# A change to a kernel

A Trainium2 kernel in Tile. Each change is traced through the code before it is run; then its result is given, and at the end why.

## The inputs

The reference program's inputs, by name, type and shape:

~~~text
x: float32 [16, 1024, 128]
adj: float32 [16, 1024, 1024]
nodemask: int32 [16, 1024]
L0_gnn_W_self_w: float32 [128, 128]
L0_gnn_W_self_b: float32 [128]
L0_gnn_W_nb_w: float32 [128, 128]
L0_gnn_W_nb_b: float32 [128]
L0_gnn_A1_w: float32 [256, 128]
L0_gnn_A1_b: float32 [128]
L0_gnn_A2_w: float32 [128, 1]
L0_gnn_A2_b: float32 [1]
L1_gnn_Wr1: float32 [128, 128]
L1_gnn_Wx1: float32 [128, 128]
L1_gnn_b1: float32 [128]
L1_gnn_g1: float32 [128]
L1_gnn_be1: float32 [128]
L1_gnn_Wr2: float32 [128, 128]
L1_gnn_Wx2: float32 [128, 128]
L1_gnn_b2: float32 [128]
L1_gnn_g2: float32 [128]
L1_gnn_be2: float32 [128]
L1_gnn_Wr3: float32 [128, 128]
L1_gnn_Wx3: float32 [128, 128]
L1_gnn_b3: float32 [128]
L1_gnn_g3: float32 [128]
L1_gnn_be3: float32 [128]
L1_gnn_Wl: float32 [384, 128]
L1_gnn_bl: float32 [128]
L2_gnn_W: float32 [128, 128]
L2_gnn_b: float32 [128]
L3_gnn_B: float32 [128, 128]
~~~

## The kernel

This version passes the check below. Parts that the changes do not touch are left out, as marked.

~~~python
from contextlib import ExitStack
import numpy as np
import concourse.bass as bass
import concourse.tile as tile
from concourse import mybir
# ... lines 6 to 11 stand in the diff
U8 = mybir.dt.uint8
AF = mybir.ActivationFunctionType
ALU = mybir.AluOpType
AX = mybir.AxisListType
PSUM = bass.MemoryType.PSUM
DRAM = bass.MemoryType.DRAM
B, N, F = 16, 1024, 128
P = 128
T = N // P
LN_EPS = 1e-5
# ... lines 22 to 28 left out
    return bass.AP(tensor=ap.tensor, offset=ap.offset, ap=[[0, P], [1, n]])
class Consts:
    pass
def load_consts(nc, cp, t):
    c = Consts()
    c.ident = cp.tile([P, P], F32, name="ident")
# ... lines 35 to 39 left out
    c.half = cp.tile([P, T], F32, name="half")
    nc.gpsimd.memset(c.half, 0.5)
    return c
def layernorm_tail(nc, small, c, z, mv, out):
    ve = small.tile([P, T], F32, name="ve")
    nc.gpsimd.tensor_tensor(ve, mv[:, :, 1], c.eps, ALU.add)
    rstd = small.tile([P, T], F32, name="rstd")
    nc.gpsimd.tensor_tensor(rstd, ve, c.mhalf, ALU.pow)
    for it in range(T):
        nc.vector.tensor_scalar(
            out[:, it, :], z[:, it, :], mv[:, it, 0:1], rstd[:, it : it + 1],
            op0=ALU.subtract, op1=ALU.mult,
        )
def row_stats(nc, small, z, mv, n=P):
    st = small.tile([P, 6], F32, name="st")
    nc.vector.bn_stats(st[:n], z)
    nc.vector.bn_aggr(mv, st[:n])
# ... lines 57 to 59 left out
    mf = cp.tile([P, B * T], F32, name="mf")
    nc.vector.tensor_copy(mf, mask_i)
    return mf
NG, W, C = 10, 104, 128
# ... lines 64 to 69 stand in the diff
def weave(*threads):
    threads = [[g, n, 0] for g, n in threads if g is not None]
    while threads:
        t = min(threads, key=lambda x: x[2] / x[1])
        try:
            next(t[0])
# ... lines 76 to 81 stand in the diff
    upper = i[:, None] < i[None, :]
    rank = np.zeros((P, E), np.float16)
    rank[:W, :W] = upper[:W, :W] + EDGE * same[:W, :W]
    rank[:W, W] = 1
    arrays["k_rank"] = rank
    offs = np.zeros((P, P), np.float16)
    offs[:W] = upper[:W]
    arrays["k_offs"] = offs
    step = (same.astype(np.float16) - (i[:, None] == i[None, :] + 1)).astype(np.float16)
    step[:, W:] = 0
    arrays["k_step"] = step
    arrays["k_slot"] = np.ascontiguousarray(np.broadcast_to(i, (P, P)).astype(np.float16))
    arrays["k_slot_edge"] = np.ascontiguousarray(np.broadcast_to(i + EDGE, (P, P)).astype(np.float32))
    arrays["k_id"] = np.ascontiguousarray(np.broadcast_to(i[:W] + 1, (P, W)).astype(np.float16))
    arrays["k_id_col"] = (i[:, None] + 1).astype(np.float16)
@with_exitstack
def phase_att(ctx, tc, t, c, x1_d, x1T_d, mask_d, flags):
# ... lines 99 to 110 stand in the diff
        return w
    k_rank = load("k_rank", [P, E])
    k_offs = load("k_offs", [P, P])
    k_step = load("k_step", [P, P])
    k_slot = load("k_slot", [P, C])
    k_slot_edge = load("k_slot_edge", [P, C], F32)
    k_id = load("k_id", [P, W])
# ... lines 118 to 125 stand in the diff
        def weight(name, src, shape=[P, F]):
            w = wp.tile(shape, F32, name=name)
            nc.sync.dma_start(w, src)
            return w
        wsT = weight("wsT", t["wsT"])
# ... lines 131 to 142 stand in the diff
        nc.vector.tensor_copy(bs_all, bs.to_broadcast([P, P]))
        bn_all = wp.tile([P, P], F32, name="bn_all")
        nc.vector.tensor_copy(bn_all, bn.to_broadcast([P, P]))
        a1_b = weight("a1_b", row_broadcast(t["L0_gnn_A1_b"], F))
        row_s = weight("row_s", row_broadcast(t["L0_gnn_W_self_b"], F))
        row_n = weight("row_n", row_broadcast(t["L0_gnn_W_nb_b"], F))
# ... lines 149 to 263 stand in the diff
                pq[:, :m, :], k_offs[:W], cnt[:W, n0 : n0 + m].unsqueeze(2).to_broadcast([W, m, W]),
# ... lines 265 to 293 stand in the diff
            nc.vector.tensor_tensor(
# ... lines 295 to 427 stand in the diff
        nc.vector.tensor_reduce(flags[:, k : k + 1], s, AX.X, ALU.max)
def take(g, n):
    for _ in range(n):
        try:
            next(g)
        except StopIteration:
            return
        yield
KEEP = 10
ROUNDS = 5
HALF = B // 2
# ... lines 439 to 451 left out
def rolling(tasks, depth, lag):
    todo, active, ended = list(tasks), [], set()
# ... lines 454 to 468 left out
def phase_pattern(ctx, tc, t, c, mask_d, slots_d, keep, flags):
    nc = tc.nc
    cp = ctx.enter_context(tc.tile_pool(name="q_c", bufs=1))
    mp = ctx.enter_context(tc.tile_pool(name="q_m", bufs=3))
    wp = ctx.enter_context(tc.tile_pool(name="q_w", bufs=2))
    sm = ctx.enter_context(tc.tile_pool(name="q_s", bufs=4))
    lp = ctx.enter_context(tc.tile_pool(name="q_l", bufs=1))
    ps_s = ctx.enter_context(tc.tile_pool(name="q_ps", bufs=4, space=PSUM))
    ps_b = ctx.enter_context(tc.tile_pool(name="q_pb", bufs=2, space=PSUM))
    def load(name, shape, dtype=F16):
# ... lines 479 to 487 left out
    ones = run[:, P : 2 * P]
# ... lines 489 to 493 left out
    left = cp.tile([P, B, T], F32, name="left")
# ... lines 495 to 509 left out
        nc.tensor.matmul(pu, ones, upto, start=False, stop=True)
        slot = sm.tile([P, T], F16, name="slot")
        nc.vector.scalar_tensor_tensor(slot, pu, 1.0, chosen, op0=ALU.add, op1=ALU.mult)
        oh = wp.tile([P, T, P], F16, name="oh", bufs=3)
# ... lines 514 to 523 left out
        at = sm.tile([P, 3], F32, name="at")
# ... lines 525 to 534 left out
            junk = wp.tile([P, N], BF16, name="junk")
# ... lines 536 to 567 left out
        oh = slots(b, cand, upto)
        yield
        pc = ps_s.tile([P, P + 1], F32, name="pc", tag="ps")
# ... lines 571 to 575 left out
        rows = wp.tile([P, N], F32, name="rows")
# ... lines 577 to 581 left out
        pg = ps_b.tile([P, T, P], F32, name="pg", tag="pb")
# ... lines 583 to 603 left out
        junk = sm.tile([P, P], BF16, name="junk_e", bufs=2)
# ... lines 605 to 624 left out
        shape = [P, HALF, P]
        def tiny(name):
            return sm.tile([P, HALF], F32, name=name, bufs=3)
        def wide(name, dtype=F16):
# ... lines 629 to 657 left out
        nc.vector.scalar_tensor_tensor(up, rb, EDGE, rm, op0=ALU.is_ge, op1=ALU.is_gt)
        w1, w2 = tiny("w1"), tiny("w2")
        nc.vector.tensor_scalar(w1, h, EDGE, None, op0=ALU.add)
        nc.vector.scalar_tensor_tensor(w2, h, 2.0, big, op0=ALU.mult, op1=ALU.mult)
        nc.vector.tensor_scalar(w2, w2, EDGE, None, op0=ALU.add)
        py = ps_b.tile(shape, F32, name="py", tag="pb")
# ... lines 664 to 668 left out
        nc.vector.scalar_tensor_tensor(low, py, EDGE, y1, op0=ALU.is_ge, op1=ALU.mult)
# ... lines 670 to 679 left out
        own = wide("own")
# ... lines 681 to 727 left out
        oh = slots(B + b, lone, upto)
        yield
        pc = ps_s.tile([P, 1], F32, name="pc", tag="ps")
# ... lines 731 to 744 left out
    nc.vector.tensor_scalar(keep.lone, keep.lone, 1.0, None, op0=ALU.min)
# ... lines 746 to 759 left out
def phase_conv(ctx, tc, t, c, x1_d, x1T_d, slots_d, keep, uT_d, uT):
    nc = tc.nc
    wp = ctx.enter_context(tc.tile_pool(name="b_w", bufs=2))
    cp = ctx.enter_context(tc.tile_pool(name="b_c", bufs=1))
    small = ctx.enter_context(tc.tile_pool(name="b_s", bufs=4))
    ps_q = ctx.enter_context(tc.tile_pool(name="b_pq", bufs=2, space=PSUM))
# ... lines 766 to 770 left out
    nc.vector.tensor_scalar(valid, keep.node, 0.0, None, op0=ALU.is_gt)
# ... lines 772 to 799 left out
    for layer in (1, 2, 3):
# ... lines 801 to 803 left out
        bias = wp.tile([P, F], F32, name="bias")
# ... lines 805 to 813 left out
        H, Q, R, S = {}, {}, {}, {}
# ... lines 815 to 836 left out
            pq = ps_q.tile([P, T, F], F32, name="pq")
# ... lines 838 to 908 left out
        mv = small.tile([P, 2], F32, name="mv")
# ... lines 910 to 919 left out
        sc = small.tile([P, 2], F32, name="sc")
# ... lines 921 to 927 left out
        nc.vector.tensor_tensor(bn[:, 0:1], sc[:, 1:2], gb[:, 0:1], ALU.mult)
        nc.vector.tensor_tensor(sc[:, 0:1], mean[:, 0:1], bn[:, 0:1], ALU.mult)
        nc.vector.tensor_tensor(bn[:, 1:2], gb[:, 1:2], sc[:, 0:1], ALU.subtract)
# ... lines 931 to 933 left out
    for b0 in range(0, B, 2):
        extra(b0, (2,))
        if b0 < 4:
            for b in (b0, b0 + 1):
                store_slots(nc, x1_d, keep, b)
def store_slots(nc, x1_d, keep, b):
    for k in (b, B + b):
        nc.gpsimd.indirect_dma_start(
            x1_d[b], bass.IndirectOffsetOnAxis(ap=keep.row[:, k : k + 1], axis=0),
# ... lines 943 to 949 stand in the diff
    wp = ctx.enter_context(tc.tile_pool(name="e_w", bufs=2))
    small = ctx.enter_context(tc.tile_pool(name="e_s", bufs=4))
    ps_p = ctx.enter_context(tc.tile_pool(name="e_pp", bufs=2, space=PSUM))
    ps_g = ctx.enter_context(tc.tile_pool(name="e_pg", bufs=4, space=PSUM))
    ps_t = ctx.enter_context(tc.tile_pool(name="e_pt", bufs=2, space=PSUM))
# ... lines 955 to 961 left out
    for i in range(2):
        v = cp.tile([P, T, F + 1], F32, name=f"vals{i}")
        nc.vector.memset(v[:, :, F : F + 1], 1.0)
        vals.append(v)
    def turned(x):
        xT = wp.tile([P, N], F32, name="xT")
        for half in range(2):
            pt = ps_t.tile([P, 4, P], F32, name="pt")
            for j in range(4):
# ... lines 971 to 976 stand in the diff
        s.adj = ap.tile([P, T, N], F32, name="adj")
        nc.sync.dma_start(s.adj, t["adjT"][b].rearrange("(t p) i -> p t i", p=P))
        s.x = wp.tile([P, T, F], F32, name="x")
        nc.sync.dma_start(s.x, x1_d[b].rearrange("(t p) f -> p t f", p=P))
        h = []
        for l in range(2):
            hT = wp.tile([P, N], F32, name=f"h{l}", bufs=1)
# ... lines 984 to 989 stand in the diff
            pp = ps_p.tile([P, F], F32, name="pp")
            for l in range(3):
                nc.tensor.matmul(pp, h[l][:, at], keep.wl[:, l, :], start=l == 0, stop=l == 2)
# ... lines 993 to 995 left out
            row_stats(nc, small, s.x[:, it, :], mv[:, it, :])
        layernorm_tail(nc, small, c, s.x, mv, s.x)
    def layer2(b):
        s = S[b]
        xT = turned(s.x)
        v = vals[b % 2]
        for it in range(T):
            pp = ps_p.tile([P, F], F32, name="pp")
            nc.tensor.matmul(pp, xT[:, it * P : (it + 1) * P], w2, start=True, stop=True)
            nc.vector.tensor_tensor(v[:, it, :F], pp, b2, ALU.add)
        deg = small.tile([P, T], F32, name="deg")
        mv = small.tile([P, T, 2], F32, name="mv")
        for it in range(T):
            pg = ps_g.tile([P, F + 1], F32, name="pg")
# ... lines 1010 to 1023 left out
    def layer3(b):
        s = S[b]
        xT = turned(s.x)
# ... lines 1027 to 1031 left out
        mv = small.tile([P, T, 2], F32, name="mv")
        for it in range(T):
            pg = ps_g.tile([P, F + 1], F32, name="pg")
            for jt in range(T):
                nc.tensor.matmul(
                    pg[:, :F], s.adj[:, jt, it * P : (it + 1) * P], v[:, jt, :],
                    start=jt == 0, stop=jt == T - 1,
                )
            o = small.tile([P, F], F32, name="o", bufs=2)
            nc.vector.tensor_tensor(o, pg[:, :F], v[:, it, :], ALU.add)
# ... lines 1042 to 1044 left out
            row_stats(nc, small, s.x[:, it, :], mv[:, it, :])
        y = ys[b % 2]
        layernorm_tail(nc, small, c, s.x, mv, y)
        nc.gpsimd.dma_start(out[b].rearrange("(t p) f -> p t f", p=P), y)
    start(0)
    for b in range(B):
        layer2(b)
        if b + 4 < B:
            store_slots(nc, x1_d, keep, b + 4)
# ... lines 1054 to 1059 stand in the diff
    cp = ctx.enter_context(tc.tile_pool(name="a_c", bufs=1))
    lp = ctx.enter_context(tc.tile_pool(name="a_l", bufs=2))
    small = ctx.enter_context(tc.tile_pool(name="a_s", bufs=4))
    ps_sc = ctx.enter_context(tc.tile_pool(name="a_psc", bufs=2, space=PSUM))
    ps_a = ctx.enter_context(tc.tile_pool(name="a_pa", bufs=2, space=PSUM))
    def load(name, src, shape):
        w = cp.tile(shape, F32, name=name)
        nc.sync.dma_start(w, src)
# ... lines 1068 to 1071 left out
    w_nb = load("w_nb", t["L0_gnn_W_nb_w"], [P, F])
# ... lines 1073 to 1083 left out
    a1_b = load("a1_b", column(t["L0_gnn_A1_b"]), [P, 1])
# ... lines 1085 to 1091 left out
    def prepare(b):
        d = D[b] = Consts()
        xT = lp.tile([P, N], F32, name="xT", bufs=1)
        nc.sync.dma_start(xT, t["xT"][b])
        d.x = lp.tile([P, T, F], F32, name="x_rows")
# ... lines 1097 to 1100 left out
        for w, bias, w2, bias2, to in (
            (w_self, b_self, a1_i, a1_b, d.aT), (w_nb, b_nb, a1_j, None, d.cT)
        ):
# ... lines 1104 to 1106 left out
                pa = ps_a.tile([P, 512], F32, name="pa")
# ... lines 1108 to 1112 left out
                pa = ps_a.tile([P, 512], F32, name="pa")
# ... lines 1114 to 1121 left out
            pa = ps_a.tile([P, 2, 2 * F], F32, name="pa")
# ... lines 1123 to 1129 left out
        d.mv = lp.tile([P, T, 2], F32, name="mv_rows")
# ... lines 1131 to 1138 left out
        nc.vector.tensor_reduce(nmax, sc, AX.X, ALU.max, negate=True)
# ... lines 1140 to 1142 left out
        nc.scalar.activation(e, sc, AF.Exp, bias=nmax, accum_out=total)
# ... lines 1144 to 1147 left out
        for half in range(2):
            pa = ps_a.tile([P, 4, P], F32, name="pa")
# ... lines 1150 to 1157 left out
        pa = ps_a.tile([P, 512], F32, name="pa")
        for jt in range(T):
            nc.tensor.matmul(pa[:, :F], eT[:, jt, :], d.h[:, jt, F:], start=jt == 0, stop=jt == T - 1)
        yield
        h = small.tile([P, F], F32, name="h_new", bufs=2)
# ... lines 1163 to 1173 left out
        xT1 = lp.tile([P, T, P], F32, name="x1T", tag="eT")
        for half in range(2):
            pa = ps_a.tile([P, 4, P], F32, name="pa")
# ... lines 1177 to 1181 left out
    for _ in prepare(0):
# ... lines 1183 to 1198 left out
            sc = ps_sc.tile([P, N], F32, name="sc")
# ... lines 1200 to 1221 left out
        for _ in g:
            pass
@with_exitstack
def phase_dil(ctx, tc, t, c, R_d, RT_d):
    nc = tc.nc
    cp = ctx.enter_context(tc.tile_pool(name="d_c", bufs=1))
    dp = ctx.enter_context(tc.tile_pool(name="d_d", bufs=2))
# ... lines 1229 to 1241 left out
    ones = cp.tile([P, 1], F32, name="ones")
# ... lines 1243 to 1249 left out
    S = {}
    def build_rows(k, r0):
        if r0 == 0:
            S[k] = dp.tile([P, P, P], U8, name="S")
        ld = dp.tile([P, AC, P], F32, name="adj_seg")
# ... lines 1255 to 1262 left out
        ld = dp.tile([P, CH, P], U8, name="rt_seg")
# ... lines 1264 to 1268 left out
        rows = S[k][:n, r0 : r0 + CH, :]
# ... lines 1270 to 1338 left out
    for _ in dilation():
# ... lines 1340 to 1343 left out
    cp = ctx.enter_context(tc.tile_pool(name="b_c", bufs=1))
    ap = ctx.enter_context(tc.tile_pool(name="b_a", bufs=2))
    wp = ctx.enter_context(tc.tile_pool(name="b_w", bufs=2))
    small = ctx.enter_context(tc.tile_pool(name="b_s", bufs=4))
    ps_p = ctx.enter_context(tc.tile_pool(name="b_pp", bufs=2, space=PSUM))
    ps_g = ctx.enter_context(tc.tile_pool(name="b_pg", bufs=4, space=PSUM))
# ... lines 1350 to 1362 left out
        bias = wp.tile([P, F], F32, name="bias")
# ... lines 1364 to 1410 left out
                pg = ps_g.tile([P, F + 1], F32, name="pg")
# ... lines 1412 to 1423 left out
                junk = small.tile([P, F], F32, name="junk", bufs=2)
# ... lines 1425 to 1437 left out
        mv = small.tile([P, 2], F32, name="mv")
# ... lines 1439 to 1442 left out
        sc = small.tile([P, 2], F32, name="sc")
# ... lines 1444 to 1449 left out
def phase_c(ctx, tc, t, c, x1_d, hT_d, uT, bn, ys, out):
    nc = tc.nc
    cp = ctx.enter_context(tc.tile_pool(name="c_c", bufs=1))
    ap = ctx.enter_context(tc.tile_pool(name="c_a", bufs=2))
    wp = ctx.enter_context(tc.tile_pool(name="c_w", bufs=2))
    small = ctx.enter_context(tc.tile_pool(name="c_s", bufs=4))
    ps_p = ctx.enter_context(tc.tile_pool(name="c_pp", bufs=2, space=PSUM))
    ps_g = ctx.enter_context(tc.tile_pool(name="c_pg", bufs=4, space=PSUM))
# ... lines 1458 to 1475 left out
        xT = wp.tile([P, N], F32, name="xT")
        for half in range(2):
# ... lines 1478 to 1482 left out
    S = {}
    def start(b):
        s = S[b] = Consts()
        s.adj = ap.tile([P, T, N], F32, name="adj")
# ... lines 1487 to 1499 left out
        mv = small.tile([P, T, 2], F32, name="mv")
# ... lines 1501 to 1516 left out
        xT = turned(s.x)
# ... lines 1518 to 1523 left out
        mv = small.tile([P, T, 2], F32, name="mv")
        for it in range(T):
            pg = ps_g.tile([P, F + 1], F32, name="pg")
# ... lines 1527 to 1542 left out
        xT = turned(s.x)
# ... lines 1544 to 1548 left out
        mv = small.tile([P, T, 2], F32, name="mv")
        for it in range(T):
            pg = ps_g.tile([P, F + 1], F32, name="pg")
# ... lines 1552 to 1571 left out
def general(tc, t, c, x1_d, x1T_d, hT_d, ys, out):
    with tc.tile_pool(name="g_dram", bufs=1, space=DRAM) as dram:
# ... lines 1574 to 1578 left out
        with tc.tile_pool(name="g_uT", bufs=1) as up:
            uT = up.tile([P, B * N], F32, name="g_uT")
# ... lines 1581 to 1584 left out
def kernel_body(ctx: ExitStack, tc: tile.TileContext, t, out):
    nc = tc.nc
    dram = ctx.enter_context(tc.tile_pool(name="dram", bufs=1, space=DRAM))
    cp = ctx.enter_context(tc.tile_pool(name="const", bufs=1))
    c = load_consts(nc, cp, t)
    x1_d = [dram.tile([N, F], F32, name=f"x1_d{b}") for b in range(B)]
    x1T_d = dram.tile([B, F, N], F32, name="x1T_d")
    mask_d = dram.tile([B, N, N], F16, name="mask_d")
    slots_d = dram.tile([P, B, P], F32, name="slots_d")
    hT_d = [dram.tile([B, F, N], F32, name=f"hT_d{l}") for l in range(2)]
    keep = Consts()
    keep.index = cp.tile([P, 2 * B], I32, name="keep_index")
    keep.inner = cp.tile([P, 2 * B], I32, name="keep_inner")
    keep.row = cp.tile([P, 2 * B], I32, name="keep_row")
    keep.node = cp.tile([P, 2 * B], F32, name="keep_node")
    keep.lone = cp.tile([P, B], F32, name="keep_lone")
    keep.plain = cp.tile([P, B, T], F16, name="keep_plain")
    keep.bn = [cp.tile([P, 2], F32, name=f"keep_bn{l}") for l in range(3)]
    flags = cp.tile([P, FLAGS], F32, name="flags")
    nc.vector.memset(flags, 0.0)
    phase_att(tc, t, c, x1_d, x1T_d, mask_d, flags)
# ... lines 1606 to 1619 stand in the diff
    nc = tc.nc
    with tc.tile_pool(name="f_s", bufs=1) as fp, tc.tile_pool(name="f_p", bufs=1, space=PSUM) as pp:
        any_row = fp.tile([P, 1], F32, name="any_row")
        nc.vector.tensor_reduce(any_row, flags, AX.X, ALU.max)
        ones = fp.tile([P, 1], F32, name="flag_ones")
        nc.vector.memset(ones, 1.0)
        rows = pp.tile([1, 1], F32, name="flag_rows")
        nc.tensor.matmul(rows, any_row, ones, start=True, stop=True)
        flag = fp.tile([1, 1], I32, name="flag")
        nc.vector.tensor_copy(flag, rows)
        return nc.values_load(flag, min_val=0, max_val=P)
def kernel(**inputs):
    import concourse.bacc as _bacc
    from concourse.bass_utils import run_bass_kernel_spmd as _run
# ... lines 1634 to 1665 left out
~~~

## The check

Each version is built for the chip and then run in the instruction-level simulator with its race detector on. The run must end, and the outputs must be finite and agree with the reference within bounds. A version can fail by a data race, a semaphore race, a deadlock, NaN or inf, wrong values, a read of memory that it has not written, or a refusal by the build. The simulator fills memory that was never written with NaN and refuses most reads of bytes that still belong to an earlier tile. Tile gives a tile its slot at its first write; tiles of one tag take their slots in the order in which the code first writes them, while other ready work may be reordered; a deadlock over slots is found when the kernel is built.

## Change 1, to the kernel above

~~~diff
--- before.py
+++ after.py
@@ -6,6 +6,7 @@
 from concourse._compat import with_exitstack
 from concourse.masks import make_identity
 F32 = mybir.dt.float32
+F32R = mybir.dt.float32r
 BF16 = mybir.dt.bfloat16
 F16 = mybir.dt.float16
 I32 = mybir.dt.int32
@@ -64,6 +65,9 @@
 NP = NG * W
 E = W + 1
 LAST = N - (NG - 1) * W
+BANDS = NG // 2
+UNITS = NG + 1
+CHUNKS = ((0, 4), (4, 8), (8, 11))
 EDGE = 256.0
 SCORE_MAX = 60.0
 FLAGS = 11
@@ -76,6 +80,8 @@
             t[2] += 1
         except StopIteration:
             threads.remove(t)
+def band(r):
+    return [(i, j) for i in (r, NG - 1 - r) for j in range(i, NG)]
 def constants(arrays):
     i = np.arange(P)
     same = i[:, None] == i[None, :]
@@ -99,12 +105,10 @@
     nc = tc.nc
     cp = ctx.enter_context(tc.tile_pool(name="t_c", bufs=1))
     lp = ctx.enter_context(tc.tile_pool(name="t_l", bufs=2))
-    oh = ctx.enter_context(tc.tile_pool(name="t_o", bufs=1))
     sm = ctx.enter_context(tc.tile_pool(name="t_s", bufs=4))
-    ps_w = ctx.enter_context(tc.tile_pool(name="t_pw", bufs=3, space=PSUM))
-    ps_g = ctx.enter_context(tc.tile_pool(name="t_pg", bufs=3, space=PSUM))
+    ps_w = ctx.enter_context(tc.tile_pool(name="t_pw", bufs=2, space=PSUM))
+    ps_g = ctx.enter_context(tc.tile_pool(name="t_pg", bufs=2, space=PSUM))
     ps_a = ctx.enter_context(tc.tile_pool(name="t_pa", bufs=1, space=PSUM))
-    ps_i = ctx.enter_context(tc.tile_pool(name="t_pi", bufs=1, space=PSUM))
     def load(name, shape, dtype=F16):
         w = cp.tile(shape, dtype, name=name)
         nc.sync.dma_start(w, t[name])
@@ -118,8 +122,12 @@
     k_id_col = load("k_id_col", [P, 1])
     off_diag = cp.tile([P, W], F16, name="off_diag")
     nc.vector.tensor_scalar(off_diag, c.ident[:, :W], 0.0, None, op0=ALU.is_equal)
+    zeros = cp.tile([P, 3 * (F + 1)], BF16, name="zeros")
+    nc.vector.memset(zeros, 0.0)
+    ones = cp.tile([P, W], BF16, name="ones_w")
+    nc.vector.memset(ones, 1.0)
     w_all = cp.tile([P, 4 * F], F32, name="w_all")
-    bias = cp.tile([P, 4 * F], F32, name="bias")
+    bias3 = cp.tile([P, 4 * F], BF16, name="bias3")
     w_a2 = cp.tile([P, F], F32, name="w_a2")
     nc.sync.dma_start(w_a2, row_broadcast(t["L0_gnn_A2_w"], F))
     with tc.tile_pool(name="t_w", bufs=1) as wp:
@@ -131,12 +139,12 @@
         wnT = weight("wnT", t["wnT"])
         a1_i = weight("a1_i", t["L0_gnn_A1_w"][0:F, :])
         a1_j = weight("a1_j", t["L0_gnn_A1_w"][F : 2 * F, :])
-        nc.sync.dma_start(w_all[:, 2 * F : 3 * F], t["L0_gnn_W_nb_w"])
+        nc.sync.dma_start(w_all[:, :F], t["L0_gnn_W_nb_w"])
         nc.sync.dma_start(w_all[:, 3 * F :], t["L0_gnn_W_self_w"])
         pw = ps_w.tile([P, 512], F32, name="pw")
         nc.tensor.matmul(pw[:, :F], wsT, a1_i, start=True, stop=True)
         nc.tensor.matmul(pw[:, F : 2 * F], wnT, a1_j, start=True, stop=True)
-        nc.scalar.copy(w_all[:, : 2 * F], pw[:, : 2 * F])
+        nc.scalar.copy(w_all[:, F : 3 * F], pw[:, : 2 * F])
         bs = weight("bs", t["L0_gnn_W_self_b"].rearrange("(p o) -> p o", o=1), [P, 1])
         bn = weight("bn", t["L0_gnn_W_nb_b"].rearrange("(p o) -> p o", o=1), [P, 1])
         bs_all = wp.tile([P, P], F32, name="bs_all")
@@ -149,115 +157,116 @@
         pw = ps_w.tile([P, 512], F32, name="pw")
         nc.tensor.matmul(pw[:, :F], bs_all, a1_i, start=True, stop=False)
         nc.tensor.matmul(pw[:, :F], bn_all, a1_j, start=False, stop=True)
-        nc.vector.memset(bias[:, F : 3 * F], 0.0)
-        nc.vector.tensor_tensor(bias[:, :F], pw[:, :F], a1_b, ALU.add)
+        bias = wp.tile([P, 4 * F], F32, name="bias")
+        nc.vector.memset(bias, 0.0)
+        nc.vector.tensor_tensor(bias[:, F : 2 * F], pw[:, :F], a1_b, ALU.add)
         nc.vector.tensor_tensor(bias[:, 3 * F :], row_s, row_n, ALU.add)
+        rows = wp.tile([P, 4 * F], F32, name="rows")
+        part = wp.tile([P, 4 * F], BF16, name="part")
+        for k in range(3):
+            nc.vector.tensor_copy(part, bias)
+            nc.vector.tensor_tensor(bias, bias, part, ALU.subtract)
+            if k == 0:
+                nc.vector.tensor_scalar(rows, part, c.ident[:, 0:1], None, op0=ALU.mult)
+            else:
+                nc.vector.scalar_tensor_tensor(
+                    rows, part, c.ident[:, k : k + 1], rows, op0=ALU.mult, op1=ALU.add
+                )
+        nc.vector.tensor_copy(bias3, rows)
     MT = [cp.tile([P, NG, (NG - 1) * W + P], F16, name=f"mask{i}") for i in range(2)]
     for m in MT:
         nc.gpsimd.memset(m, 0.0)
-    ld_last = cp.tile([P, N], F32, name="ld_last")
-    nc.gpsimd.memset(ld_last, 0.0)
-    QS = [cp.tile([P, NG, C], F16, name=f"qs{i}") for i in range(2)]
+    QS = [cp.tile([P, UNITS, C], F16, name=f"qs{i}") for i in range(2)]
     for q in QS:
         nc.gpsimd.memset(q, 0.0)
-    HG = [cp.tile([P, NG, F + 1], F32, name=f"hg{i}") for i in range(2)]
+    HG = [cp.tile([P, 4, 2, F + 1], F32, name=f"hg{i}") for i in range(3)]
+    for g in HG:
+        nc.gpsimd.memset(g, 1.0)
     self_edge = cp.tile([P, B, NG], F32, name="self_edge")
     nc.sync.dma_start(self_edge, t["adj_diag"])
     nc.vector.tensor_scalar(self_edge, self_edge, 0.0, None, op0=ALU.is_gt)
-    seen_neg = cp.tile([P, B * NG], F32, name="seen_neg")
-    seen_one_way = cp.tile([P, B * NG], F32, name="seen_one_way")
+    seen_one_way = cp.tile([P, B * BANDS, 2], F32, name="seen_one_way")
     seen_total = cp.tile([P, B], F32, name="seen_total")
     seen_score = cp.tile([P, B], F32, name="seen_score")
     seen_self = cp.tile([P, B * NG], F32, name="seen_self")
     seen_z = cp.tile([P, B * NG], F32, name="seen_z")
-    for s in (seen_neg, seen_one_way, seen_total, seen_score, seen_self):
+    for s in (seen_one_way, seen_total, seen_score, seen_self):
         nc.vector.memset(s, 0.0)
     nc.vector.memset(seen_z, 1.0)
     S = {}
+    PA = [ps_a.tile([P, 3, F + 1], F32, name=f"pa{k}") for k in range(4)]
+    def clear(k):
+        nc.tensor.matmul(
+            PA[k][:W].rearrange("p a f -> p (a f)"), zeros[:, :W], zeros, start=True, stop=True,
+            skip_group_check=True,
+        )
     def masks(b):
         mt = MT[b % 2]
         for s in range(NG):
             n = W if s < NG - 1 else LAST
-            ld = lp.tile([P, N], F32, name="ld") if s < NG - 1 else ld_last
+            ld = lp.tile([P, N], F32, name="ld")
             nc.sync.dma_start(ld[:n], t["adjT"][b, s * W : s * W + n, :])
-            nc.gpsimd.tensor_scalar(mt[:W, s, :N], ld[:W], 0.0, None, op0=ALU.is_gt)
-            junk = lp.tile([P, N], BF16, name="neg", bufs=1)
-            k = b * NG + s
-            nc.scalar.activation(
-                junk[:W], ld[:W], AF.Relu, scale=-1.0, accum_out=seen_neg[:W, k : k + 1]
-            )
-            yield
-            d = mt[:W, s, s * W : (s + 1) * W]
-            nc.gpsimd.tensor_tensor(d, d, off_diag[:W], ALU.mult)
+            nc.gpsimd.tensor_scalar(mt[:n, s, :N], ld[:n], 0.0, None, op0=ALU.is_gt)
+            d = mt[:n, s, s * W : (s + 1) * W]
+            nc.gpsimd.tensor_tensor(d, d, off_diag[:n], ALU.mult)
             nc.sync.dma_start(mask_d[b, s * W : s * W + n, :], mt[:n, s, :N])
             yield
     def projections(b):
         d = S[b] = Consts()
-        d.xT = lp.tile([P, NP], F32, name="xT")
-        nc.sync.dma_start(d.xT, t["xTp"][b])
-        d.x = lp.tile([P, NG, F], F32, name="x_rows")
-        nc.sync.dma_start(d.x[:W], t["xp"][b].rearrange("(s p) f -> p s f", p=W))
-        d.ch = lp.tile([P, NG, 3, 2 * F], BF16, name="ch")
-        d.mv = lp.tile([P, NG, 2], F32, name="mv")
-        d.sc = lp.tile([P, NG * NG], F32, name="sc")
-        d.off = lp.tile([P, NG * NG], F32, name="off")
+        xT = lp.tile([P, NP], F32, name="xT", bufs=1)
+        nc.sync.dma_start(xT, t["xTp"][b])
+        d.parts = {}
+        d.hs = lp.tile([P, NG, F], F32, name="hs")
+        d.sc = lp.tile([P, BANDS * UNITS * 2], F32, name="sc")
+        nc.vector.memset(d.sc, 0.0)
+        d.off = lp.tile([P, BANDS * UNITS], F32, name="off")
         nc.vector.memset(d.off, 0.0)
-        yield
-        for s in range(NG):
+        for s in (*range(4, NG), *range(4)):
             pw = ps_w.tile([P, 512], F32, name="pw")
-            pc = pw[:W, : 2 * F]
-            nc.tensor.matmul(pc, d.xT[:, s * W : (s + 1) * W], w_all[:, F : 3 * F], start=True, stop=True)
-            split(pc, d.ch[:W, s], 2 * F)
-            yield
-    def split(src, parts, n, on_vector=True):
-        rest = sm.tile([P, n], F32, name=f"rest{n}", bufs=2)
-        r = rest[:W]
-        nc.scalar.copy(parts[:, 0, :], src)
-        eng = nc.vector if on_vector else nc.gpsimd
-        eng.tensor_tensor(r, src, parts[:, 0, :], ALU.subtract)
-        nc.gpsimd.tensor_copy(parts[:, 1, :], r)
-        nc.gpsimd.tensor_tensor(parts[:, 2, :], r, parts[:, 1, :], ALU.subtract)
+            nc.tensor.matmul(pw[:W], xT[:, s * W : (s + 1) * W], w_all, start=True, stop=False)
+            nc.tensor.matmul(pw[:W], ones, bias3, start=False, stop=True)
+            hi = d.parts[s] = lp.tile([P, 2, 3 * F], F32R, name=f"parts{s}", bufs=1 if s < 4 else 2)
+            nc.scalar.copy(hi[:W, 0, :], pw[:W, : 3 * F])
+            nc.vector.tensor_tensor(hi[:W, 1, :], pw[:W, : 3 * F], hi[:W, 0, :], ALU.subtract)
+            nc.scalar.copy(d.hs[:W, s, :], pw[:W, 3 * F :])
+            z = sm.tile([P, F], F32, name="z_self", bufs=2)
+            nc.scalar.copy(z[:W], pw[:W, 2 * F : 3 * F])
+            yield
+            nc.vector.tensor_tensor(z[:W], pw[:W, F : 2 * F], z[:W], ALU.add)
+            k = b * NG + s
+            nc.vector.scalar_tensor_tensor(
+                z[:W], z[:W], 0.0, w_a2[:W], op0=ALU.max, op1=ALU.mult, accum_out=seen_self[:W, k : k + 1]
+            )
+            yield
     OH = {}
-    def blocks(b, i):
+    def blocks(b, r):
         d = S[b]
-        k = b * NG + i
-        nb = NG - i
-        at = slice(i * W, i * W + P)
+        mt = MT[b % 2]
+        todo = band(r)
+        k = b * BANDS + r
         pw = ps_w.tile([P, 512], F32, name="pw")
-        nc.tensor.matmul(pw[:W], d.xT[:, i * W : (i + 1) * W], w_all, start=True, stop=True)
-        rows = sm.tile([P, 4, F], F32, name="rows", bufs=3)
-        nc.vector.tensor_tensor(rows[:W].rearrange("p a f -> p (a f)"), pw[:W], bias[:W], ALU.add)
-        a3 = sm.tile([P, 3, F], BF16, name="a3", bufs=3)
-        split(rows[:W, 0, :], a3[:W], F, on_vector=False)
-        d.rows, d.a3 = {**getattr(d, "rows", {}), i: rows}, {**getattr(d, "a3", {}), i: a3}
-        z = sm.tile([P, F], F32, name="z_self", bufs=2)
-        nc.gpsimd.tensor_tensor(z[:W], rows[:W, 0, :], rows[:W, 1, :], ALU.add)
-        nc.vector.scalar_tensor_tensor(
-            z[:W], z[:W], 0.0, w_a2[:W], op0=ALU.max, op1=ALU.mult, accum_out=seen_self[:W, k : k + 1]
-        )
-        yield
-        mt = MT[b % 2]
-        pw = ps_w.tile([P, 512], F32, name="pw")
-        for n in range(nb):
-            nc.tensor.matmul(pw[:, n : n + 1], mt[:W, i + n, at], k_rank[:W, W : W + 1], start=True, stop=True)
-        cnt = sm.tile([P, NG], F16, name="cnt", bufs=2)
-        nc.scalar.copy(cnt[:W, :nb], pw[:W, :nb])
-        yield
-        nc.tensor.matmul(pw[:, 16 : 16 + nb], k_offs[:W], cnt[:W, :nb], start=True, stop=True)
-        off = d.off[:E, i * NG + i : i * NG + NG]
-        nc.scalar.copy(off, pw[:E, 16 : 16 + nb])
-        yield
-        g = sm.tile([P, NG, C], F16, name="g", bufs=2)
+        for n, (i, j) in enumerate(todo):
+            nc.tensor.matmul(
+                pw[:, n : n + 1], mt[:W, j, i * W : i * W + P], k_rank[:W, W : W + 1], start=True, stop=True
+            )
+        cnt = sm.tile([P, UNITS], F16, name="cnt", bufs=2)
+        nc.scalar.copy(cnt[:W], pw[:W, :UNITS])
+        yield
+        nc.tensor.matmul(pw[:, 16 : 16 + UNITS], k_offs[:W], cnt[:W], start=True, stop=True)
+        off = d.off[:E, r * UNITS : (r + 1) * UNITS]
+        nc.scalar.copy(off, pw[:E, 16 : 16 + UNITS])
+        yield
+        g = sm.tile([P, UNITS, C], F16, name="g", bufs=1)
         nc.vector.tensor_tensor(
-            g[:E, :nb, :],
-            k_slot[:E].unsqueeze(1).to_broadcast([E, nb, C]),
-            off.unsqueeze(2).to_broadcast([E, nb, C]),
+            g[:E],
+            k_slot[:E].unsqueeze(1).to_broadcast([E, UNITS, C]),
+            off.unsqueeze(2).to_broadcast([E, UNITS, C]),
             ALU.is_ge,
         )
         yield
         q = QS[k % 2]
-        for n0 in range(0, nb, 4):
-            m = min(4, nb - n0)
+        for n0 in range(0, UNITS, 4):
+            m = min(4, UNITS - n0)
             pw = ps_w.tile([P, 512], F32, name="pw")
             pq = pw[:, : 4 * W].rearrange("p (n w) -> p n w", w=W)
             nc.tensor.matmul(
@@ -265,29 +274,34 @@
                 start=True, stop=False,
             )
             for n in range(m):
+                i, j = todo[n0 + n]
                 nc.tensor.matmul(
-                    pq[:, n, :], mt[:W, i + n0 + n, at], k_rank[:W, :W], start=False, stop=n == m - 1
+                    pq[:, n, :], mt[:W, j, i * W : i * W + P], k_rank[:W, :W], start=False, stop=n == m - 1
                 )
             nc.scalar.copy(q[:W, n0 : n0 + m, :W], pq[:W, :m, :])
             yield
-        junk = sm.tile([P, NG, W], BF16, name="one_way", bufs=1)
-        nc.vector.scalar_tensor_tensor(
-            junk[:W, :nb, :], q[:W, :nb, :W], EDGE,
-            mt[:W, i, i * W : NP].rearrange("p (n w) -> p n w", w=W),
-            op0=ALU.is_ge, op1=ALU.not_equal, accum_out=seen_one_way[:W, k : k + 1],
-        )
-        yield
-        o = OH[b, i] = oh.tile([P, nb, 2, C], BF16, name=f"oh{i}", bufs=2 if i < 3 else 1)
-        for n0 in range(0, nb, 4):
-            m = min(4, nb - n0)
+        at = 0
+        for half, i in enumerate((r, NG - 1 - r)):
+            nb = NG - i
+            junk = sm.tile([P, NG, W], BF16, name="one_way", bufs=1)
+            nc.vector.scalar_tensor_tensor(
+                junk[:W, :nb, :], q[:W, at : at + nb, :W], EDGE,
+                mt[:W, i, i * W : NP].rearrange("p (n w) -> p n w", w=W),
+                op0=ALU.is_ge, op1=ALU.not_equal, accum_out=seen_one_way[:W, k, half : half + 1],
+            )
+            at += nb
+            yield
+        o = sm.tile([P, UNITS, 2, C], BF16, name="oh_b", bufs=1)
+        wide = OH[b, r] = Consts()
+        wide.ends = lp.tile([P, UNITS, 2, C], F32R, name="oh")
+        for n0 in range(0, UNITS, 4):
+            m = min(4, UNITS - n0)
             pw = ps_w.tile([P, 4, C], F32, name="pw")
-            nc.tensor.matmul(
-                pw[:, :m, :], k_step[:E], g[:E, n0 : n0 + m, :], start=True, stop=True
-            )
+            nc.tensor.matmul(pw[:, :m, :], k_step[:E], g[:E, n0 : n0 + m, :], start=True, stop=True)
             nc.scalar.copy(o[:W, n0 : n0 + m, 0, :], pw[:W, :m, :])
             yield
-        for n0 in range(0, nb, 4):
-            m = min(4, nb - n0)
+        for n0 in range(0, UNITS, 4):
+            m = min(4, UNITS - n0)
             pw = ps_w.tile([P, 4, C], F32, name="pw")
             for n in range(m):
                 nc.tensor.matmul(pw[:, n, :], q[:W, n0 + n, :], o[:W, n0 + n, 0, :], start=True, stop=True)
@@ -295,133 +309,194 @@
                 o[:W, n0 : n0 + m, 1, :], pw[:W, :m, :],
                 k_slot_edge[:W].unsqueeze(1).to_broadcast([W, m, C]), ALU.is_equal,
             )
-            yield
-    def ends(b, i, j):
-        if j >= i:
-            o = OH[b, i]
-            return o[:W, j - i, 0, :], o[:W, j - i, 1, :]
-        o = OH[b, j]
-        return o[:W, i - j, 1, :], o[:W, i - j, 0, :]
-    G = {}
-    def gather(b, i):
+            nc.scalar.copy(wide.ends[:W, n0 : n0 + m], o[:W, n0 : n0 + m])
+            yield
+        pw = ps_w.tile([P, 512], F32, name="pw")
+        for n in range(UNITS):
+            for e in range(2):
+                nc.tensor.matmul(
+                    pw[:, 2 * n + e : 2 * n + e + 1], o[:W, n, e, :], k_id_col[:W], start=True, stop=True
+                )
+            if n % 4 == 3:
+                yield
+        wide.ids = sm.tile([P, 2 * UNITS], F32, name="ids", bufs=3)
+        nc.scalar.copy(wide.ids, pw[:, : 2 * UNITS])
+        yield
+    def reversed_parts(x):
+        return bass.AP(
+            tensor=x.tensor, offset=x.offset + 2 * F, ap=[list(x.ap[0]), [-F, 3], [1, F]]
+        )
+    count = [0]
+    def gather(b, r, lo, hi):
         d = S[b]
-        a3 = d.a3[i]
-        hg = HG[(b * NG + i) % 2]
-        ids = ps_i.tile([P, NG], F32, name="ids")
-        for j0 in range(0, NG, 2):
-            pg = ps_g.tile([P, 2, 2 * F], F32, name="pg")
-            for n in range(2):
-                j = j0 + n
-                own, other = ends(b, i, j)
-                for p in range(3):
-                    nc.tensor.matmul(pg[:, n, :], other, d.ch[:W, j, p, :], start=p == 0, stop=False)
-                for p in range(3):
-                    nc.tensor.matmul(pg[:, n, :F], own, a3[:W, p, :], start=False, stop=p == 2)
-                nc.tensor.matmul(ids[:, j : j + 1], own, k_id_col[:W], start=True, stop=True)
-            for n in range(2):
-                at = i * NG + j0 + n
+        wide = OH[b, r]
+        todo = band(r)
+        hg = HG[count[0] % 3]
+        count[0] += 1
+        ends = []
+        for u in range(lo, hi):
+            i, j = todo[u]
+            own, other = wide.ends[:W, u, 0, :], wide.ends[:W, u, 1, :]
+            pg = ps_g.tile([P, 4, F], F32, name="pg")
+            flat = pg.rearrange("p a f -> p (a f)")
+            for p in range(2):
+                nc.tensor.matmul(
+                    flat[:, : 3 * F], own, d.parts[i][:W, p, :], start=p == 0, stop=False,
+                    skip_group_check=True,
+                )
+            for p in range(2):
+                nc.tensor.matmul(
+                    pg[:, 1:, :], other, reversed_parts(d.parts[j][:W, p, :]), start=False, stop=p == 1,
+                    skip_group_check=True,
+                )
+            at = (r * UNITS + u) * 2
+            for e in range(2 if j > i else 1):
                 junk = sm.tile([P, F], F32, name="junk", bufs=2)
                 nc.vector.scalar_tensor_tensor(
-                    junk, pg[:, n, :F], 0.0, w_a2, op0=ALU.max, op1=ALU.mult,
-                    accum_out=d.sc[:, at : at + 1],
-                )
-            at = i * NG + j0
-            nc.scalar.activation(hg[:, j0 : j0 + 2, F], d.sc[:, at : at + 2], AF.Exp)
-            for n in range(2):
-                nc.scalar.activation(
-                    hg[:, j0 + n, :F], pg[:, n, F:], AF.Copy, scale=hg[:, j0 + n, F : F + 1]
-                )
-            yield
-        es = sm.tile([P, 1], F32, name="es", bufs=2)
-        k = b * NG + i
-        nc.scalar.activation(es[:W], seen_self[:W, k : k + 1], AF.Exp)
-        idc = sm.tile([P, NG], F16, name="idc", bufs=2)
-        nc.scalar.copy(idc, ids)
-        G[b, i] = (hg, es, idc)
-        yield
-    def finish(b, i):
+                    junk, pg[:, 1 + e, :], 0.0, w_a2, op0=ALU.max, op1=ALU.mult,
+                    accum_out=d.sc[:, at + e : at + e + 1],
+                )
+            nc.scalar.copy(hg[:, u - lo, :, :F], pg[:, 0:4:3, :])
+            yield
+        at = (r * UNITS + lo) * 2
+        ex = sm.tile([P, 8], F32, name="ex", bufs=3)
+        nc.scalar.activation(ex[:, : 2 * (hi - lo)], d.sc[:, at : at + 2 * (hi - lo)], AF.Exp)
+        G[b, r, lo] = hg, ex
+        yield
+    G = {}
+    def scatter(b, r, lo, hi):
+        wide = OH[b, r]
+        hg, ex = G.pop((b, r, lo))
+        todo = band(r)
+        for u in range(lo, hi):
+            i, j = todo[u]
+            we = sm.tile([P, 2, W], F32, name="we", bufs=5)
+            for e in range(2 if j > i else 1):
+                eng = (nc.vector, nc.gpsimd)[e]
+                k = 2 * (u - lo) + e
+                eng.tensor_scalar(
+                    we[:, e, :], k_id, wide.ids[:, 2 * u + e : 2 * u + e + 1], ex[:, k : k + 1],
+                    op0=ALU.is_equal, op1=ALU.mult,
+                )
+            for e, s in enumerate((i, j)[: 2 if j > i else 1]):
+                nc.tensor.matmul(
+                    PA[s // 3][:W, s % 3, :], we[:, e, :], hg[:, u - lo, 1 - e, :], start=False, stop=True,
+                    skip_group_check=True,
+                )
+            yield
+        if hi == UNITS:
+            OH.pop((b, r))
+    def collect(b):
         d = S[b]
-        k = b * NG + i
-        hg, es, idc = G.pop((b, i))
-        rows = d.rows.pop(i)
-        d.a3.pop(i)
-        nc.gpsimd.tensor_tensor(es[:W], es[:W], self_edge[:W, b, i : i + 1], ALU.mult)
-        we = sm.tile([P, NG, W], F32, name="we", bufs=2)
-        pa = ps_a.tile([P, F + 1], F32, name="pa")
-        for j0 in (0, 5):
-            nc.vector.tensor_tensor(
-                we[:, j0 : j0 + 5, :], k_id.unsqueeze(1).to_broadcast([P, 5, W]),
-                idc[:, j0 : j0 + 5].unsqueeze(2).to_broadcast([P, 5, W]), ALU.is_equal,
-            )
-            yield
-        for j in range(NG):
-            nc.tensor.matmul(pa[:W], we[:, j, :], hg[:, j, :], start=j == 0, stop=j == NG - 1)
-            if j % 2:
+        d.sums = lp.tile([P, NG, F + 1], F32, name="sums", bufs=1)
+        for k in range(4):
+            n = 3 if k < 3 else 1
+            nc.scalar.copy(d.sums[:W, 3 * k : 3 * k + n, :], PA[k][:W, :n, :])
+            if b + 1 < B:
+                clear(k)
+    def finish(b):
+        d = S.pop(b)
+        x = lp.tile([P, NG, F], F32, name="x_rows", bufs=1)
+        nc.sync.dma_start(x[:W], t["xp"][b].rearrange("(s p) f -> p s f", p=W))
+        es = sm.tile([P, NG], F32, name="es", bufs=2)
+        k = slice(b * NG, (b + 1) * NG)
+        nc.scalar.activation(es[:W], seen_self[:W, k], AF.Exp)
+        nc.gpsimd.tensor_tensor(es[:W], es[:W], self_edge[:W, b, :], ALU.mult)
+        nc.vector.tensor_reduce(seen_total[:, b : b + 1], d.off, AX.X, ALU.max)
+        nc.vector.tensor_reduce(seen_score[:, b : b + 1], d.sc, AX.X, ALU.max)
+        own = lp.tile([P, NG, F], F32, name="own", bufs=1)
+        for s in range(NG):
+            nc.gpsimd.tensor_tensor(own[:W, s, :], d.parts[s][:W, 0, :F], d.parts[s][:W, 1, :F], ALU.add)
+            if s % 2:
                 yield
-        z = seen_z[:W, k : k + 1]
-        nc.vector.tensor_tensor(z, pa[:W, F:], es[:W], ALU.add)
-        rz = sm.tile([P, 1], F32, name="rz")
-        nc.vector.reciprocal(rz[:W], z)
-        h = sm.tile([P, F], F32, name="h_new", bufs=2)
-        nc.vector.scalar_tensor_tensor(h[:W], rows[:W, 2, :], es[:W], pa[:W, :F], op0=ALU.mult, op1=ALU.add)
-        yield
-        nc.vector.scalar_tensor_tensor(h[:W], h[:W], rz[:W], rows[:W, 3, :], op0=ALU.mult, op1=ALU.add)
-        nc.vector.scalar_tensor_tensor(d.x[:W, i, :], h[:W], 0.0, d.x[:W, i, :], op0=ALU.max, op1=ALU.add)
-        row_stats(nc, sm, d.x[:W, i, :], d.mv[:W, i, :], W)
-        yield
-        if i < NG - 1:
-            return
-        nc.vector.tensor_reduce(seen_total[:, b : b + 1], d.off, AX.X, ALU.max)
-        nc.vector.tensor_reduce(
-            seen_score[:, b : b + 1], d.sc, AX.X, ALU.max
-        )
+        nc.vector.tensor_tensor(seen_z[:W, k], d.sums[:W, :, F], es[:W], ALU.add)
+        rz = sm.tile([P, NG], F32, name="rz", bufs=2)
+        nc.vector.reciprocal(rz[:W], seen_z[:W, k])
+        yield
+        mv = sm.tile([P, NG, 2], F32, name="mv", bufs=2)
+        for s0 in range(0, NG, 5):
+            s = slice(s0, s0 + 5)
+            shape = [W, 5, F]
+            h = own[:W, s, :]
+            nc.gpsimd.tensor_tensor(h, h, es[:W, s].unsqueeze(2).to_broadcast(shape), ALU.mult)
+            nc.gpsimd.tensor_tensor(h, h, d.sums[:W, s, :F], ALU.add)
+            yield
+            nc.vector.tensor_tensor(h, h, rz[:W, s].unsqueeze(2).to_broadcast(shape), ALU.mult)
+            yield
+            nc.vector.tensor_tensor(h, h, d.hs[:W, s, :], ALU.add)
+            yield
+            nc.vector.scalar_tensor_tensor(x[:W, s, :], h, 0.0, x[:W, s, :], op0=ALU.max, op1=ALU.add)
+            yield
+            for g in range(s0, s0 + 5):
+                row_stats(nc, sm, x[:W, g, :], mv[:W, g, :], W)
+                if g % 2:
+                    yield
         ve = sm.tile([P, NG], F32, name="ve", bufs=2)
-        nc.gpsimd.tensor_scalar(ve[:W], d.mv[:W, :, 1], LN_EPS, None, op0=ALU.add)
+        nc.gpsimd.tensor_scalar(ve[:W], mv[:W, :, 1], LN_EPS, None, op0=ALU.add)
         rstd = sm.tile([P, NG], F32, name="rstd", bufs=2)
         nc.gpsimd.tensor_tensor(rstd[:W], ve[:W], c.mhalf[:W, 0:1].to_broadcast([W, NG]), ALU.pow)
         yield
         for s in range(NG):
             nc.vector.tensor_scalar(
-                d.x[:W, s, :], d.x[:W, s, :], d.mv[:W, s, 0:1], rstd[:W, s : s + 1],
+                x[:W, s, :], x[:W, s, :], mv[:W, s, 0:1], rstd[:W, s : s + 1],
                 op0=ALU.subtract, op1=ALU.mult,
             )
             if s % 3 == 2:
                 yield
         m = (NG - 1) * W
-        nc.gpsimd.dma_start(x1_d[b][:m].rearrange("(s p) f -> p s f", p=W), d.x[:W, : NG - 1, :])
-        nc.gpsimd.dma_start(x1_d[b][m:], d.x[:LAST, NG - 1, :])
-        x1T = lp.tile([P, NP], F32, name="x1T", tag="xT")
+        nc.gpsimd.dma_start(x1_d[b][:m].rearrange("(s p) f -> p s f", p=W), x[:W, : NG - 1, :])
+        nc.gpsimd.dma_start(x1_d[b][m:], x[:LAST, NG - 1, :])
         for s0 in range(0, NG, 4):
             m = min(4, NG - s0)
             pw = ps_w.tile([P, 512], F32, name="pw")
             for s in range(m):
-                nc.tensor.transpose(pw[:, s * W : (s + 1) * W], d.x[:W, s0 + s, :], c.ident[:W, :W])
-            nc.scalar.copy(x1T[:, s0 * W : (s0 + m) * W], pw[:, : m * W])
-            yield
-        nc.gpsimd.dma_start(x1T_d[b], x1T[:, :N])
-    def rest(g):
-        yield from g
-    weave((masks(0), 1), (projections(0), 1))
+                nc.tensor.transpose(pw[:, s * W : (s + 1) * W], x[:W, s0 + s, :], c.ident[:W, :W])
+            x1T = lp.tile([P, 4 * W], F32, name="x1T")
+            nc.scalar.copy(x1T[:, : m * W], pw[:, : m * W])
+            n = min(N - s0 * W, m * W)
+            nc.gpsimd.dma_start(x1T_d[b][:, s0 * W : s0 * W + n], x1T[:, :n])
+            yield
+    for k in range(4):
+        clear(k)
+    weave((masks(0), 1), (projections(0), 2))
     weave((blocks(0, 0), 1))
-    todo = [(b, i) for b in range(B) for i in range(NG)]
-    side = None
-    for k, (b, i) in enumerate(todo):
-        if i == 0 and b + 1 < B:
-            side = (x for g in (masks(b + 1), projections(b + 1)) for x in g)
-        threads = [(gather(b, i), 6)]
-        if k + 1 < len(todo):
-            if i == NG - 1:
-                for _ in side:
+    todo = [(b, r, *ch) for b in range(B) for r in range(BANDS) for ch in CHUNKS]
+    PER = BANDS * len(CHUNKS)
+    fin = nxt = None
+    for k, (b, r, lo, hi) in enumerate(todo):
+        at = k % PER
+        if at == 0 and b + 1 < B:
+            side, parts = masks(b + 1), projections(b + 1)
+        if lo == 0 and k + 3 < len(todo):
+            nxt = blocks(*todo[k + 3][:2])
+        threads = [(gather(b, r, lo, hi), hi - lo + 1)]
+        if k:
+            threads.append((scatter(*todo[k - 1]), todo[k - 1][3] - todo[k - 1][2]))
+        if b + 1 < B:
+            if at < 12:
+                threads.append((take(side, 1), 1))
+            if at >= 2:
+                threads.append((take(parts, 2), 2))
+        if nxt is not None:
+            threads.append((take(nxt, 7 if lo < 8 else 99), 7))
+        if fin is not None:
+            threads.append((take(fin, 4), 4))
+        weave(*threads)
+        if k and at == 0:
+            if fin is not None:
+                for _ in fin:
                     pass
-            threads.append((blocks(*todo[k + 1]), 4 + 3 * ((NG - todo[k + 1][1] + 3) // 4)))
-        if k:
-            threads.append((finish(*todo[k - 1]), 13))
-        if side is not None:
-            threads.append((take(side, 4), 4))
-        weave(*threads)
-    weave((finish(*todo[-1]), 13))
+            collect(b - 1)
+            fin = finish(b - 1)
+    weave((scatter(*todo[-1]), 1))
+    if fin is not None:
+        for _ in fin:
+            pass
+    collect(B - 1)
+    for _ in finish(B - 1):
+        pass
     for k, (s, limit, op) in enumerate((
-        (seen_neg, 0.0, ALU.is_gt), (seen_one_way, 0.0, ALU.is_gt), (seen_total, float(C), ALU.is_gt),
+        (seen_one_way.rearrange("p a b -> p (a b)"), 0.0, ALU.is_gt), (seen_total, float(C), ALU.is_gt),
         (seen_score, SCORE_MAX, ALU.is_gt), (seen_self, SCORE_MAX, ALU.is_gt), (seen_z, 1e-20, ALU.is_lt),
     )):
         nc.vector.tensor_scalar(s, s, limit, None, op0=op)
@@ -943,7 +1018,7 @@
             keep.xs[:, k, :], None, bounds_check=N - 1, oob_is_err=False,
         )
 @with_exitstack
-def phase_end(ctx, tc, t, c, x1_d, keep, uT_d, uT, ys, out):
+def phase_end(ctx, tc, t, c, x1_d, keep, uT_d, uT, ys, out, flags):
     nc = tc.nc
     ap = ctx.enter_context(tc.tile_pool(name="e_a", bufs=2))
     cp = ctx.enter_context(tc.tile_pool(name="e_c", bufs=1))
@@ -971,6 +1046,7 @@
                 nc.tensor.transpose(pt[:, j, :], x[:, half * 4 + j, :], c.ident)
             nc.scalar.copy(xT[:, half * 512 : half * 512 + 512], pt.rearrange("p t i -> p (t i)"))
         return xT
+    seen_neg = cp.tile([P, B * T], F32, name="seen_neg")
     S = {}
     def start(b):
         s = S[b] = Consts()
@@ -984,6 +1060,12 @@
             nc.sync.dma_start(hT, uT_d[l][b])
             h.append(hT)
         h.append(uT[:, b * N : (b + 1) * N])
+        for jt in range(T):
+            junk = wp.tile([P, N], BF16, name="neg", bufs=1)
+            k = b * T + jt
+            nc.scalar.activation(
+                junk, s.adj[:, jt, :], AF.Relu, scale=-1.0, accum_out=seen_neg[:, k : k + 1]
+            )
         mv = small.tile([P, T, 2], F32, name="mv")
         for it in range(T):
             at = slice(it * P, (it + 1) * P)
@@ -1054,6 +1136,8 @@
         if b + 1 < B:
             start(b + 1)
         layer3(b)
+    nc.vector.tensor_scalar(seen_neg, seen_neg, 0.0, None, op0=ALU.is_gt)
+    nc.vector.tensor_reduce(flags[:, 5:6], seen_neg, AX.X, ALU.max)
 @with_exitstack
 def phase_dense(ctx, tc, t, c, x1_d, x1T_d):
     nc = tc.nc
@@ -1606,14 +1690,14 @@
     with tc.tile_pool(name="late", bufs=1) as lp:
         ys = [lp.tile([P, T, F], F32, name=f"y{i}") for i in range(2)]
         phase_pattern(tc, t, c, mask_d, slots_d, keep, flags)
-        special = read_flags(tc, flags)
         with tc.tile_pool(name="uT", bufs=1) as up:
             uT = up.tile([P, B * N], F32, name="uT")
             keep.xs = up.tile([P, 2 * B, F], F32, name="keep_xs")
             keep.wl = up.tile([P, 3, F], F32, name="keep_wl")
             keep.bl = up.tile([P, F], F32, name="keep_bl")
             phase_conv(tc, t, c, x1_d, x1T_d, slots_d, keep, hT_d, uT)
-            phase_end(tc, t, c, x1_d, keep, hT_d, uT, ys, out)
+            phase_end(tc, t, c, x1_d, keep, hT_d, uT, ys, out, flags)
+        special = read_flags(tc, flags)
         with tc.If(special > 0):
             general(tc, t, c, x1_d, x1T_d, hT_d, ys, out)
 def read_flags(tc, flags):
~~~

### Trace

1. The diff in order.
 - Names: adds `F32R`, `BANDS=5`, `UNITS=11`, `CHUNKS` and `band(r)`.
 - Pools of `phase_att`: drops `t_o` and `t_pi`; `t_pw` and `t_pg` go to 2 buffers; `t_pa` now holds four named tiles.
 - Constants: `zeros`, `ones`, `bias3`; `w_all` columns are reordered; `bias` becomes three bf16 rows.
 - Buffers: `QS` gets 11 units, `HG` becomes three `[P,4,2,F+1]`, `seen_neg` leaves, `PA`/`clear` arrive.
 - `masks` writes only `[:n]` rows; `projections` writes `parts{s}` in F32R, with one slot for s<4.
 - `blocks` works per band; `gather`, `scatter`, `collect`, `finish` and the driver are new.
 - `phase_end` computes `seen_neg` into `flags[:, 5:6]`; `read_flags` moves after it.

2. PSUM. `t_pw` takes 2 banks, `t_pg` 2, and `pa0`..`pa3` 4, so 8 in all. `PA` is 3·129·4 = 1548 bytes and `pg` is 4·128·4 = 2048, each within one bank. The count fits.

3. Bands. r=0 gives i=0 (10 units) and i=9 (1); r=2 gives 8+3; r=4 gives 6+5. All are 11, so `UNITS` and the chunks of 4, 4 and 3 agree. The one-way test uses `q[:W, at : at + nb]` with `at` advanced by `nb`, against `mt[:W, i, i * W : NP]`, which has nb·104 columns.

4. Masks. Does the last segment read unwritten rows now that `ld_last` is gone? n=88 and every access is `ld[:n]` or `mt[:n]`; rows 88..103 of `mt` keep the earlier memset. Columns 1024..1063 are never rewritten. Closed.

5. Bias. Every partition of `bias` holds the same row. Part k is masked with `c.ident[:, k : k + 1]`, so partition k alone keeps it. `ones` times `bias3` sums rows 0, 1, 2 and thus restores the bias. It joins the fp32 product with `start=False` on the same 104 partitions and 512 columns, so the bits are set and it adds.

6. Is the accumulation in `pg` right? `w_all` order is neighbour, a, c, self. The `own` matmul with `start=p == 0` clears the bank and fills slots 0..2 with h_i, a_i, c_i. The reversed pattern starts at 2F with step -F and gives c_j, a_j, h_j to slots 1..3. Slots 1 and 2 have set bits and add; slot 3 has clear bits and overwrites on p=0, then adds. The PSUM page of the Trainium skill states this per-column behaviour. Scores are a_i+c_j and c_i+a_j; `pg[:, 0:4:3, :]` gives h_i and h_j. `scatter` sends `hg[..., 1 - e, :]` to `(i, j)[e]`, the opposite endpoint. Correct.

7. `PA` is written with `start=False` by `scatter`. `clear` writes zeros with `start=True` over 387 columns of 104 partitions, setting the bits on all four quadrants. Every later target `PA[s // 3][:W, s % 3, :]` lies inside; s=9 is bank 3, slot 0. At k=15 the weave issues the last scatter of batch 0, then `collect(0)` copies and clears, and batch 1 scatters only from k=16. Tile orders the copy and the clear on those tiles. `PA` rows 104..127 are never read.

8. Unwritten reads. `HG` is all ones at first and only `:F` is rewritten, so the weight-sum column survives. `d.sc` is zeroed, so the skipped e=1 column of a diagonal unit gives exp(0), unused. Empty slots have id 0 while `k_id` starts at 1. `q` is zeroed beyond W. `ids` gets 22 columns from `o[:W, n, e, :]` with 128 output partitions. `hs`, `parts` and `ends` are read at `[:W]` only. Closed.

9. Operands. Both sides of the new `pg` matmuls are F32R, and their producers write F32R tiles. DVE instructions take one PSUM input each: `z` is first copied to SBUF. GpSimd reads `k_id`, `ids`, `ex`, `parts` and `sums`, all SBUF; `pg` is read by DVE and ScalarE only. How the builder treats a hand-made `bass.AP` on a tile is not printed; its offsets stay inside the row.

10. Driver. `masks` yields 10 times and is taken in at=0..11. `projections` yields 20 times, two per step in at=2..11. `blocks(b+1, 0)` starts at at=12, after both. `blocks` yields 17 times: 7, 7, then the rest under 99 before the next band's gather. `G` is filled a step before `scatter` pops it; `OH` is popped after the last chunk.

11. Can `parts0` with one slot deadlock? `parts0(b+1)` is written at at=8 of batch b, but `finish(b)` reads `d.parts[0](b)` later in the code. The write must wait for that read. The read is `own[:W, s, :]` on GpSimd, needing only `parts0(b)` and the slot of `own`; it does not need `collect(b)`. That slot is released when `finish(b-1)` ends its h lines, which need batch b-1 sums, `es`, `rz`, `hs` and `x`, whose slot waits for `finish(b-2)`. So the read is ready work that can move ahead; no cycle follows. s=3 is last gathered in band 3 and its rewrite waits only for that and the same add.

12. `hs` has two slots: `hs(b+1)` from at=2 waits for `finish(b-1)`. That work needs no `pw` before its `hs` read, so two blocked `pw` tiles do not hold it. `sums(b)` waits on `finish(b-1)` in the same one-way direction.

13. SBUF bytes per partition, padded to 32. `t_c`: 6592+42560+5632+12384+640+2048 = 69856. `t_l`: 8192+4160+12288+36864+10240+1344+22528+5184+5120+5120+3328 = 114368. `t_s`: 18016. These make 202240; constants and `keep` add about 1600, giving 203840 against about 212,800. `t_w` is 4672+5120 = 9792; were it counted beside every later tile, the total would be 213632, about 800 over. But `t_w` closes before `MT`, `QS`, `HG` and all `t_l` tiles are created, so its life does not overlap them. Whether the allocator reuses that room is not printed; it stays a residual risk for a build refusal.

14. `phase_end`. `seen_neg` has 128 columns; `start(b)` runs for all 16 batches and writes b·8+jt, so every column is filled on 128 partitions. The flag loop now covers five entries, 0..4, leaving column 5 free for `flags[:, 5:6]`, as the old six entries left 6 onward to others. `read_flags` follows the write, and `general` follows `phase_end`. New space is 2048+512 bytes.

15. Weighing. No ordering or value fault was found. The riskiest new access is the single-slot `parts{s}`, closed by the early-ready `own` add; the next risk is `t_w` space. The forecast is a pass, with a build refusal the likeliest miss.

Verdict before the run: it passes the check (chance of passing: 66 in 100).

### Result

The version was refused by the build.

~~~text
ValueError: Not enough space for pool "t_w" with 9.5625 kb per partition, max_allocated=0 in MemoryType.SB. There was 8.78125 kb per partition left
  Pool allocated at kernel.py:133
  line 1747, in kernel: kernel_body(tc, t, out)
~~~

## Trying a fix

Step 13 named this risk: its 9792 bytes for `t_w` are the 9.5625 kb requested, against 8.78125 kb left, 800 bytes short. `bias3` can replace the 2048-byte `rows` exactly, since each partition keeps at most one bf16 part.

~~~diff
--- before.py
+++ after.py
@@ -162,5 +162,4 @@
         nc.vector.tensor_tensor(bias[:, F : 2 * F], pw[:, :F], a1_b, ALU.add)
         nc.vector.tensor_tensor(bias[:, 3 * F :], row_s, row_n, ALU.add)
-        rows = wp.tile([P, 4 * F], F32, name="rows")
         part = wp.tile([P, 4 * F], BF16, name="part")
         for k in range(3):
@@ -168,10 +167,9 @@
             nc.vector.tensor_tensor(bias, bias, part, ALU.subtract)
             if k == 0:
-                nc.vector.tensor_scalar(rows, part, c.ident[:, 0:1], None, op0=ALU.mult)
+                nc.vector.tensor_scalar(bias3, part, c.ident[:, 0:1], None, op0=ALU.mult)
             else:
                 nc.vector.scalar_tensor_tensor(
-                    rows, part, c.ident[:, k : k + 1], rows, op0=ALU.mult, op1=ALU.add
-                )
-        nc.vector.tensor_copy(bias3, rows)
+                    bias3, part, c.ident[:, k : k + 1], bias3, op0=ALU.mult, op1=ALU.add
+                )
     MT = [cp.tile([P, NG, (NG - 1) * W + P], F16, name=f"mask{i}") for i in range(2)]
     for m in MT:
~~~

`t_w` falls to 7744 bytes, or 7.5625 kb, so it fits in 8.78125 kb with 1248 bytes spare. Writing bf16 sums in place rounds nothing, because all other terms on a partition are zero. No pool or count grows. The remaining risk is a fault the early refusal hid, such as the single-slot `parts0`, the hand-made access pattern or the F32R operands. Chance of passing: 68 in 100.

The patched version passed the check.

The run confirms that the patched version fits and passes the check; it was not run on a chip. The patch cures the shortage for the check: it takes 2048 bytes off `t_w`, adds no order and gives up no part of the change. The in-place `bias3` sums stay exact. Untested: `wsT` and `wnT` could move to a pool that closes before a second one, holding `bias`, `rows` and `part`, opens.

## Why change 1 failed

A pool's whole size counts while it is open. The rule comes from the message together with step 13's sum: the room left fits only if `t_c`, `t_l` and `t_s` count in full, with the tiles made after `t_w` closes. Before the change `t_w` lacked the 5120 bytes of `bias`, `rows` and `part` and took 4672, which would fit in the 8992 bytes left here; with them it asks for 9792.

On a chip. The build refuses this version, so no program exists and nothing reaches a chip.

The trace in hindsight. Step 13 went wrong. It formed the right size for `t_w` and saw an overrun when that was added to the open pools. It then set the overrun aside: "But `t_w` closes before `MT`, `QS`, `HG` and all `t_l` tiles are created, so its life does not overlap them." That treats the lives of tiles as the lives of pools. In the printed code `t_c`, `t_l` and `t_s` are entered through `ctx.enter_context` before `t_w`, and hold across its whole `with` block. The roughly 800 bytes over should have led to a refusal forecast.

Its "about 1600" for constants and `keep` holds: with 203840 taken and 8992 left, the message implies 212832 bytes in all. Step 15 then ranked the space second to `parts{s}` and forecast a pass. The pass of the patched version bears out that `parts{s}` causes no deadlock.

Step 4 has a harmless slip: it says that columns 1024..1063 are never rewritten, but for s=9 `d` is `mt[:n, s, s * W : (s + 1) * W]`, columns 936 to 1039, so the product with `off_diag` rewrites columns 1024 to 1039. They held zeros and stay zero, so its conclusion stands.

To carry over. When a change adds tiles to a pool, whether short-lived or long-lived, add up the full sizes of all pools open at the same time, including their tiles made later in the code, and treat any overrun as a refusal.
